# A change to a kernel

A Trainium2 kernel in raw Bass. Each change is traced through the code before it is run; then its result is given, and at the end why.

## The inputs

From the reference program:

~~~python
kernel_name = 'mk_xattn_ffn_d1_seqx_r8_1d90e1'
~~~

The reference program's inputs, by name, type and shape:

~~~text
x: float32 [4, 256, 256]
ctx_512: float32 [4, 256, 64]
mask_SxS2_bk1: bool [256, 256]
mask_BxS2_bf0: bool [4, 256]
L0_xattn_Wq: float32 [64, 64]
L0_xattn_bq: float32 [64]
L0_xattn_Wk: float32 [64, 64]
L0_xattn_bk: float32 [64]
L0_ffn_Wr: float32 [64, 256]
L0_ffn_router_bias: float32 [64]
L0_ffn_affinity: float32 [64, 4]
L0_ffn_te_W1: float32 [128, 256]
L0_ffn_te_b1: float32 [128]
L0_ffn_te_W2: float32 [4, 128]
L0_ffn_te_b2: float32 [4]
L0_ffn_Wg: float32 [64, 256, 64]
L0_ffn_Wu: float32 [64, 256, 64]
L0_ffn_Wd: float32 [64, 64, 256]
L0_ffn_Sg: float32 [2, 256, 256]
L0_ffn_Su: float32 [2, 256, 256]
L0_ffn_Sd: float32 [2, 256, 256]
~~~

## The kernel

This version passes the check below. Parts that the changes do not touch are left out, as marked.

~~~python
from contextlib import ExitStack
import concourse.bass as bass
from concourse import mybir
F32 = mybir.dt.float32
F16 = mybir.dt.float16
BF16 = mybir.dt.bfloat16
I32 = mybir.dt.int32
U32 = mybir.dt.uint32
U8 = mybir.dt.uint8
ALU = mybir.AluOpType
ACT = mybir.ActivationFunctionType
AX = mybir.AxisListType
P = 128
B, S, D = 4, 256, 256
H = 64
E, F, K, ND = 64, 64, 4, 4
NSH, HSH = 2, 256
N = B * S
NT = N // P
TPB = S // P
DC = D // P
HB = P // 2
NP = E // 2
OT = 16
MAXOV = 32
NG = 2 * MAXOV
ND2 = (NP + OT) // 2
SLOTS = (NP + MAXOV) * P
STEP = N
NJ = NT * K
GJ = 2 * K
BIG = 1e30
SENTINEL = -3e38
CHOSEN = 3e38
ROUND = 12582912.0
SKIP = 5001.0
EPS = 1e-5
XD = 3
XB = 2 * XD
YD = 3
GROUP_W = DC * 2 * F + D // 2
G0, G1 = 0, DC * 2 * F
MASK_BANK = (2, 3, 0, 1)
LG_BANK = (4, 6)
NC = 12
SORT_AT = 5
EARLY_SETS = 4
ADD_ORDER = ([(i, k) for k in range(3) for i in range(3)] + [(0, 3), (3, 0), (4, 0)] + [(3, 1), (4, 1), (5, 0)]
             + [(5, 1), (6, 0), (7, 0)] + [(1, 3), (2, 3), (3, 2), (3, 3), (4, 2), (4, 3), (5, 2), (5, 3),
                                           (6, 1), (6, 2), (6, 3), (7, 1), (7, 2), (7, 3)])
SET_START = (0, 9, 12, 15, 18)
UNIT_AFTER = (8, 13, 16, 20)
UNIT_AT = 11
SHARED_AFTER = (25, 27, 28, 30)
def last_add(i):
    return max(n for n, (tile, _) in enumerate(ADD_ORDER) if tile == i)
EARLY = 3
DRAIN_UNIT = EARLY + 1
UNIT_BANKS = ((0, 1), (2, 3), (4, 6), (6, 7), (6, 7), (2, 3), (0, 1), (2, 3))
NR = NJ // GJ
def build_xattn_moe(nc, x, proj, amask, kmask, router, task, b2, rbias, shared, w, out):
    z_dram = nc.dram_tensor("z_rows", (N, D), F32, kind="Internal").ap()
    y_dram = nc.dram_tensor("y_slots", (SLOTS, D), I32, kind="Internal").ap()
    with ExitStack() as ctx:
        def sb(name, shape, dt=F32):
            return ctx.enter_context(nc.sbuf_tensor(name, shape, dt))
        def sem(name):
            return ctx.enter_context(nc.semaphore(name))
        w_sb = sb("w_sb", [P, E, GROUP_W])
        wgu_v = w_sb[:, :, G0:G1].rearrange("p e (c n) -> p e c n", c=DC)
        shared_sb = sb("shared_sb", [P, NSH * 2 * DC * HSH + NSH * DC * D])
        sgu_sb = shared_sb[:, 0:NSH * 2 * DC * HSH].rearrange("p (i g c h) -> p i g c h", i=NSH, g=2, c=DC)
        sd_sb = shared_sb[:, NSH * 2 * DC * HSH:].rearrange("p (q d) -> p q d", d=D)
        proj_sb = sb("proj_sb", [P, N + 2 * H + 2])
        router_sb = sb("router_sb", [P, DC * E + DC * P + ND + 1])
        wr_sb = router_sb[:, 0:DC * E].rearrange("p (c e) -> p c e", c=DC)
        te1_sb = router_sb[:, DC * E:DC * (E + P)].rearrange("p (c j) -> p c j", c=DC)
        te2_sb = router_sb[:, DC * (E + P):DC * (E + P) + ND]
        b1_sb = router_sb[:, DC * (E + P) + ND:]
        aff_sb = sb("aff_sb", [ND, E])
        b2_sb = sb("b2_sb", [B, ND])
        rb_sb = sb("rb_sb", [P, E])
        amask_sb = sb("amask_sb", [P, TPB, S], U8)
        kmask_sb = sb("kmask_sb", [B, S], U8)
        xs = sb("xs", [P, NT, D])
        z = sb("z", [P, NT, D])
        zT = sb("zT", [P, DC, N])
        hsh = sb("hsh", [P, NSH * DC, N])
        qc = hsh[:, 0:2, :].rearrange("p a n -> p (a n)").rearrange("p (i d) -> p i d", d=D)
        qkT = sb("qkT", [P, 2, N])
        sgu_v = qkT[:, :, :].rearrange("p a (r n) -> p a r n", r=2)
        sc = sb("sc", [P, 2, TPB, S])
        amask_bf = z[:, 4, :].bitcast(BF16)
        kmask_bf = z[0:B, 6, 0:S // 2].bitcast(BF16)
        xg = sb("xg", [P, XB, D])
        xgT = sb("xgT", [P, 2, 2, DC, P])
        sg = sb("sg", [P, 2, 2, F])
        hh = sb("hh", [P, 2, 2, 2, F])
        hT = sb("hT", [P, 2, 2, P])
        ysb = sb("ysb", [P, YD, 2, D])
        tok_now = sb("tok_now", [P, 2], U32)
        ident = sb("ident", [P, P])
        ident_bf = sb("ident_bf", [P, P], BF16)
        ones_bf = sb("ones_bf", [P, P], BF16)
        tri = sb("tri", [P, P], BF16)
        tri_less = sb("tri_less", [E, E], BF16)
        lanes = sb("lanes", [P, P, GJ], F16)
        pair_lanes = sb("pair_lanes", [P, P, GJ], F16)
        e_step = sb("e_step", [1, E], BF16)
        tok_no = sb("tok_no", [P, NT])
        st = sb("st", [P, NT, 6])
        mv1 = sb("mv1", [P, NT, 2])
# ... lines 113 to 143 left out
        slot_h = sb("slot_h", [P, 2, NJ], F16)
        oh_lane = (sc[:, :, :, :].rearrange("p a c s -> p (a c s)").bitcast(F16)
                   .rearrange("p (n l j) -> p n l j", n=2, j=GJ))
        first_lane = (hsh[:, 2:4, :].rearrange("p a n -> p (a n)").bitcast(F16)
# ... lines 148 to 169 left out
        set_last = proj_sb[0:1, 864:868]
        set_i = proj_sb[0:1, 872:880].bitcast(I32).rearrange("o (a s) -> o a s", s=EARLY_SETS)
        last_slot = proj_sb[0:NJ, 880:881]
        zden = sb("zden", [P, 3, NT])
        wgt = sb("wgt", [P, NJ])
        banks = ctx.enter_context(nc.psum_tensor("pb", [P, 8, 512], F32))
        pb = [banks[:, i, :] for i in range(8)]
        ld_proj, ld_mask, ld_router = sem("ld_proj"), sem("ld_mask"), sem("ld_router")
        ld_task, ld_b2, ld_rb, ld_shared, ld_kmask = sem("ld_task"), sem("ld_b2"), sem("ld_rb"), sem("ld_shared"), sem("ld_kmask")
        ld_x = [sem(f"ld_x{b}") for b in range(B)]
        ld_w = [sem(f"ld_w{n}") for n in range(8)]
        ld_over = [sem(f"ld_over{n}") for n in range(OT // 2 + 1)]
        step_ok = sem("step_ok")
        const_ok, warm_ok, mask_bf, mask_ps = sem("const_ok"), sem("warm_ok"), sem("mask_bf"), sem("mask_ps")
        ident_ok = sem("ident_ok")
        proj_ps, qk_sb = sem("proj_ps"), sem("qk_sb")
        stat1, mv1_ok, var1, rstd1_ok, nmr1_ok, qc_ok = sem("stat1"), sem("mv1_ok"), sem("var1"), sem("rstd1_ok"), sem("nmr1_ok"), sem("qc_ok")
        score_ps, score_x, score_m, exp_ok = sem("score_ps"), sem("score_x"), sem("score_m"), sem("exp_ok")
        keep_ok, rinv_ok, x1_ok = sem("keep_ok"), sem("rinv_ok"), sem("x1_ok")
        stat2, mv2_ok, var2, rstd2_ok, nmr2_ok, z_ok = (
            sem("stat2"), sem("mv2_ok"), sem("var2"), sem("rstd2_ok"), sem("nmr2_ok"), sem("z_ok"))
        z_out = sem("z_out")
        zT_ps, zT_sb = sem("zT_ps"), sem("zT_sb")
        h1_ps, h1_ok, tl_ps, task_dve, task_exp, td_ps, tdT_ok = (
            sem("h1_ps"), sem("h1_ok"), sem("tl_ps"), sem("task_dve"), sem("task_exp"), sem("td_ps"), sem("tdT_ok"))
        logit_ps, lb_ok, top_ok, cut_ok, marked_ok, chosen_ok = (
            sem("logit_ps"), sem("lb_ok"), sem("top_ok"), sem("cut_ok"), sem("marked_ok"), sem("chosen_ok"))
        rank_ps, code_ok, code8_ok, code_step = sem("rank_ps"), sem("code_ok"), sem("code8_ok"), sem("code_step")
        count_ps, need_ok, base_ps, slot_ok = sem("count_ps"), sem("need_ok"), sem("base_ps"), sem("slot_ok")
        slot8_ok, slotf, onehot, valued, listed, tok_step = (
            sem("slot8_ok"), sem("slotf"), sem("onehot"), sem("valued"), sem("listed"), sem("tok_step"))
        cmp_ok, turns_step, expert_ps, at_ok = sem("cmp_ok"), sem("turns_step"), sem("expert_ps"), sem("at_ok")
        logit_sb, lmax_ok, lsub_ok, lexp_ok = sem("logit_sb"), sem("lmax_ok"), sem("lsub_ok"), sem("lexp_ok")
        unit_ps, unit_sb, unit_h = sem("unit_ps"), sem("unit_sb"), sem("unit_h")
        got = [sem(f"got{n}") for n in range(XB)]
        xT_ps, xT_sb, tok_set, gu_ps, silu_ok, h_ok, hT_ps, hT_sb, y_ps, y_sb = (
            sem("xT_ps"), sem("xT_sb"), sem("tok_set"), sem("gu_ps"), sem("silu_ok"), sem("h_ok"), sem("hT_ps"),
            sem("hT_sb"), sem("y_ps"), sem("y_sb"))
        zeroed = sem("zeroed")
        y_out = [sem(f"y_out{n}") for n in range(YD)]
        back = [sem(f"back{n}") for n in range(NC)]
        key_ok, sort_ok, last_ps, last_ok, row_ps, set_ok = (
            sem("key_ok"), sem("sort_ok"), sem("last_ps"), sem("last_ok"), sem("row_ps"), sem("set_ok"))
        mask_set, e_no_ok = sem("mask_set"), sem("e_no_ok")
        pick_ok, w_step = sem("pick_ok"), sem("w_step")
        down_ps, mixed, shared_in, out_ok = sem("down_ps"), sem("mixed"), sem("shared_in"), sem("out_ok")
        def x_rows(dram, b):
            return dram[b * S:(b + 1) * S, :].rearrange("(c p) d -> p c d", p=P)
        def turn_count(eng):
            eng.wait_ge(turns_step, 3)
            return eng.value_load(turns[0:1, 0:1], min_val=1, max_val=(MAXOV - OT) // 2)
        def y_buffer(n):
            b = n % NC
            return z[:, b, :] if b < NT else xg[:, 2 + b - NT, :]
        units = [(0, 0, 0), (0, 0, 1), (0, 1, 0), (1, 0, 0), (1, 1, 0), (0, 1, 1), (1, 0, 1), (1, 1, 1)]
        block = ctx.enter_context(nc.Block())
        @block.sync
        def _(sp):
            sp.dma_start(proj_sb[0:H, :], proj).then_inc(ld_proj, 16)
            sp.dma_start(xs[:, 0:TPB, :], x_rows(x, 0)).then_inc(ld_x[0], 16)
            for b in range(1, B):
                sp.dma_start(xs[:, TPB * b:TPB * (b + 1), :], x_rows(x, b)).then_inc(ld_x[b], 16)
            sp.dma_start(router_sb[:, :], router).then_inc(ld_router, 16)
            sp.dma_start(aff_sb[:, :], task).then_inc(ld_task, 16)
            sp.dma_start(b2_sb[:, :], b2.partition_broadcast(B)).then_inc(ld_b2, 16)
            sp.dma_start(rb_sb[:, :], rbias.partition_broadcast(P)).then_inc(ld_rb, 16)
            sp.dma_start(shared_sb[:, :], shared).then_inc(ld_shared, 16)
            def load_weights(n):
                sp.dma_start(w_sb[:, 8 * n:8 * (n + 1), :], w[8 * n:8 * (n + 1), :, :].rearrange("e p n -> p e n")).then_inc(ld_w[n], 16)
            for n in range(4):
                load_weights(n)
            for b in range(B):
                sp.wait_ge(z_ok, TPB * (b + 1))
                sp.dma_start(x_rows(z_dram, b), z[:, TPB * b:TPB * (b + 1), :]).then_inc(z_out, 16)
                load_weights(4 + b)
            def store(at, ring):
                return sp.dma_start(y_dram[at, :].rearrange("(i p) d -> p i d", p=P), ysb[:, ring, :, :].bitcast(I32))
            def experts_of(place):
                _, vals = nc.values_load_multi_w_load_instructions(
                    group_e[0:1, place], engines=[mybir.EngineType.SP], min_val=0, max_val=E - 1,
                    skip_runtime_bounds_check_because="VectorE has bounded the expert of every group by E - 1")
                return list(vals)
            def reload(entry, expert):
                return sp.dma_start(w_sb[:, entry, :], w[bass.ds(expert, 1), :, :].rearrange("o p n -> p (o n)"))
            n_turns = turn_count(sp)
            for d in range(ND2):
                sp.wait_ge(y_sb, d + 1)
                store(slice(2 * d * P, 2 * (d + 1) * P), d % YD).then_inc(y_out[d % YD], 16)
                if d == 0:
                    sp.wait_ge(at_ok, 2)
                if d < OT + 2 and d % 2 == 0:
                    pair = experts_of(slice(2 * d, 2 * d + 4))
                if d < OT + 2:
                    for h in range(2):
                        reload(2 * d + h, pair[2 * (d % 2) + h]).then_inc(ld_over[d // 2], 16)
            with sp.Fori(0, n_turns) as turn:
                sp.wait_ge(y_sb, turn + (ND2 + 1))
                store(bass.ds(turn * (2 * P) + 2 * ND2 * P, 2 * P), ND2 % YD).then_inc(y_out[ND2 % YD], 16)
                later = experts_of(bass.ds(turn * 4 + (2 * OT + 4), 4))
                for h in range(4):
                    reload(2 * OT + h, later[h]).then_inc(ld_over[OT // 2], 16)
            sp.wait_ge(mixed, last_add(0) + 1)
            sp.wait_ge(ld_over[OT // 2], n_turns * 64 + 64)
            for i in range(NT):
                sp.wait_ge(mixed, last_add(i) + 1)
                sp.wait_ge(shared_in, i + 1)
                sp.dma_start(out[i * P:(i + 1) * P, :], xs[:, i, :]).then_inc(out_ok, 16)
            sp.wait_ge(out_ok, 16 * NT)
        @block.gpsimd
        def _(pool):
# ... lines 280 to 324 left out
            for t in range(2 * ND2):
# ... lines 326 to 330 left out
                if t == NP:
                    pool.wait_ge(tok_step, 5)
                which = tok[:, t:t + 1] if t < NP else tok_over[:, t - NP:t - NP + 1]
                g.indirect_dma_start(xg[:, n, :], None, z_dram, bass.IndirectOffsetOnAxis(ap=which, axis=0),
                                     bounds_check=N - 1, oob_is_err=False).then_inc(got[n], 16)
            pool.wait_ge(xT_ps, ND2 - XD + 1)
            turn_no = ctx.enter_context(pool.register("turn_no"))
            pool.reg_mov(turn_no, 1)
            with pool.Fori(0, n_turns) as _:
                pool.wait_ge(tok_set, turn_no)
                pool.reg_add(turn_no, turn_no, 1)
                for i in range(2):
                    n = 2 * (ND2 % XD) + i
                    g.indirect_dma_start(xg[:, n, :], None, z_dram, bass.IndirectOffsetOnAxis(ap=tok_now[:, i:i + 1], axis=0),
                                         bounds_check=N - 1, oob_is_err=False).then_inc(got[n], 16)
            pool.wait_ge(set_ok, 5)
            sets_done = [pool.value_load(set_i[0:1, 1, early:early + 1], min_val=YD + 1, max_val=(NP + MAXOV) // 2 + YD)
                         for early in range(EARLY_SETS)]
            for n, (i, k) in enumerate(ADD_ORDER):
# ... lines 350 to 370 left out
                if n == NT:
                    pool.wait_ge(xT_ps, ND2)
                if n >= NC:
                    pool.wait_ge(mixed, n - NC + 1)
                j = i * K + k
                g.indirect_dma_start(y_buffer(n).bitcast(I32), None, y_dram,
                                     bass.IndirectOffsetOnAxis(ap=key_i[:, 1, j:j + 1].bitcast(U32), axis=0),
                                     bounds_check=bound, oob_is_err=False).then_inc(back[n % NC], 16)
        def evac_zT(act, b):
            act.wait_ge(zT_ps, b + 1)
            for c in range(DC):
                nc.scalar.activation(zT[:, c, b * S:(b + 1) * S], pb[b][:, c * S:(c + 1) * S], ACT.Identity,
                                     accum_out=zsum[:, c, b:b + 1]).then_inc(zT_sb, 1)
        @block.scalar
        def _(act):
# ... lines 386 to 392 left out
            def project(blk):
                act.wait_ge(proj_ps, blk + 1)
                for w in range(2):
                    a.activation(qkT[0:H, w, blk * 512:(blk + 1) * 512], pb[blk][w * H:(w + 1) * H, :], ACT.Identity,
                                 bias=proj_sb[0:H, N + 2 * H + w:N + 2 * H + w + 1]).then_inc(qk_sb, 1)
            def centre(b):
                act.wait_ge(nmr1_ok, b + 1)
                for i in range(TPB * b, TPB * (b + 1)):
                    a.activation(qc[:, i, :], xs[:, i, :], ACT.Identity, bias=nmr1[:, i:i + 1], scale=rstd1[:, i:i + 1]).then_inc(qc_ok, 1)
            def normalise(b):
                act.wait_ge(nmr2_ok, b + 1)
                for c in range(TPB):
                    i = TPB * b + c
                    a.activation(z[:, i, :], xs[:, i, :], ACT.Identity, bias=nmr2[:, i:i + 1], scale=rstd2[:, i:i + 1]).then_inc(z_ok, 1)
# ... lines 407 to 410 left out
            for b in range(B):
                for c in range(TPB):
                    i = TPB * b + c
                    act.wait_ge(score_m, i + 1)
                    a.activation(sc[:, b % 2, c, :], sc[:, b % 2, c, :], ACT.Exp, bias=smin[:, i:i + 1], scale=-1.0,
                                 accum_out=ssum[:, i:i + 1]).then_inc(exp_ok, 1)
                if b + 2 < B:
# ... lines 418 to 436 left out
            a.activation(logit[:, :, :], logit[:, :, :], ACT.Exp).then_inc(lexp_ok, 1)
            def unit(n):
                act.wait_ge(unit_ps, n + 1)
                if n >= 2:
                    act.wait_ge(unit_h, n - 1)
                gate_bank, up_bank = UNIT_BANKS[n]
                a.activation(sgu_v[:, 0, n % 2, :], pb[gate_bank][:, :], ACT.Silu).then_inc(unit_sb, 1)
                if n < EARLY:
                    a.activation(sgu_v[:, 1, n % 2, :], pb[up_bank][:, :], ACT.Identity).then_inc(unit_sb, 1)
            def value(r, of_tile, with_no, base):
                act.wait_ge(onehot, 2 * (base + r) + 1)
                for c in range(GJ // K):
                    i = r * GJ // K + c
                    a.activation(with_no[:, :, c * K:(c + 1) * K], of_tile[:, :, c * K:(c + 1) * K], ACT.Identity,
                                 scale=tok_no[:, i:i + 1]).then_inc(valued, 1)
            for r in range(NR):
                value(r, first_oh[:, 0, r, :, :], first_oh[:, 1, r, :, :], 0)
            for n in range(EARLY):
                unit(n)
            def gate(d, n):
                act.wait_ge(gu_ps, d + 1)
                a.activation(sg[:, n, :, :], pb[2 + n][:, 0:4 * F].rearrange("p (i f) -> p i f", i=2)[:, :, 0:F], ACT.Silu).then_inc(silu_ok, 1)
            def evac_hT(d, n):
                act.wait_ge(hT_ps, d + 1)
                a.activation(hT[:, n, :, :], pb[2 + n][:, 256:512].rearrange("p (i n) -> p i n", i=2), ACT.Identity).then_inc(hT_sb, 1)
            def evac_y(d, ring):
                act.wait_ge(y_ps, d + 1)
                for i in range(2):
                    ins = a.activation(ysb[:, ring, i, :].rearrange("p (h c) -> p h c", h=2), banks[:, 4:6, i * P:(i + 1) * P], ACT.Identity)
                ins.then_inc(y_sb, 1)
            def free_y(d):
                if d >= YD:
                    act.wait_ge(y_out[d % YD], 16 * (d // YD))
            n_turns = turn_count(act)
            for d in range(ND2):
                if d >= 2:
                    act.wait_ge(h_ok, d - 1)
                gate(d, d % 2)
                if d >= 1:
                    if d >= 3:
                        act.wait_ge(y_ps, d - 2)
                    evac_hT(d - 1, (d - 1) % 2)
                if d >= 2:
                    free_y(d - 2)
                    evac_y(d - 2, (d - 2) % YD)
                if d < NR:
                    if d >= 2:
                        act.wait_ge(listed, NR + d - 1)
                    value(d, oh_tile[:, d % 2, :, :], oh_val[:, d % 2, :, :], NR)
                if d == UNIT_AT + 7:
                    unit(EARLY)
            act.wait_ge(y_ps, ND2 - 2)
            evac_hT(ND2 - 1, (ND2 - 1) % 2)
            for d in range(ND2 - 2, ND2):
                free_y(d)
                evac_y(d, d % YD)
            with act.Fori(0, n_turns) as turn:
                d, n, ring = turn + ND2, ND2 % 2, ND2 % YD
                act.wait_ge(h_ok, d)
                gate(d, n)
                act.wait_ge(y_ps, d)
                evac_hT(d, n)
                act.wait_ge(y_out[ring], turn * 16 + 16 * (ND2 // YD))
                evac_y(d, ring)
                act.wait_ge(y_out[1], 16 * ((ND2 - 2) // YD + 1))
                act.wait_ge(y_out[2], 16 * ((ND2 - 3) // YD + 1))
            act.wait_ge(y_out[ND2 % YD], n_turns * 16 + 16 * (ND2 // YD))
            a.activation(warm[:, 1:2], warm[:, 0:1], ACT.Identity).then_inc(y_sb, YD)
            for n in range(EARLY + 1, len(units)):
                unit(n)
        @block.vector
        def _(dve):
            v = nc.vector
            v.memset(xg[:, :, :], 0.0).then_inc(zeroed, 1)
            v.memset(group_e[:, :], 0).then_inc(at_ok, 1)
            v.memset(tok_over[:, MAXOV:], 0).then_inc(tok_step, 1)
            def stats(b):
                t = slice(TPB * b, TPB * (b + 1))
                dve.wait_ge(ld_x[b], 16)
                for i in range(TPB * b, TPB * (b + 1)):
                    v.bn_stats(st[:, i, :], xs[:, i, :]).then_inc(stat1, 1)
                for i in range(TPB * b, TPB * (b + 1)):
                    dve.wait_ge(stat1, i + 1)
                    v.bn_aggr(mv1[:, i, :], st[:, i, :]).then_inc(mv1_ok, 1)
                dve.wait_ge(mv1_ok, TPB * (b + 1))
                v.tensor_scalar(veps[:, 0, t], mv1[:, t, 1], EPS, None, ALU.add).then_inc(var1, 1)
            def shift1(b):
                t = slice(TPB * b, TPB * (b + 1))
                dve.wait_ge(rstd1_ok, b + 1)
                v.scalar_tensor_tensor(nmr1[:, t], mv1[:, t, 0], -1.0, rstd1[:, t], ALU.mult, ALU.mult).then_inc(nmr1_ok, 1)
            def scores(b):
                sl = sc[:, b % 2, :, :]
                dve.wait_ge(score_ps, b + 1)
                dve.wait_ge(qc_ok, TPB * (b + 1))
                if b >= 2:
                    dve.wait_ge(x1_ok, TPB * (b - 1))
                v.scalar_tensor_tensor(sl, pb[4 + b][:, :].rearrange("p (c t) -> p c t", c=TPB), -(float(H) ** -0.5),
                                       qc[:, TPB * b:TPB * (b + 1), :], ALU.mult, ALU.mult).then_inc(score_x, 1)
                dve.wait_ge(score_x, b + 1)
                dve.wait_ge(mask_ps, b + 1)
                for c in range(TPB):
                    i = TPB * b + c
                    v.tensor_tensor_reduce(sc[:, b % 2, c, :], sc[:, b % 2, c, :], pb[MASK_BANK[b]][:, c * S:(c + 1) * S], 1.0, -SENTINEL,
                                           ALU.add, ALU.min, smin[:, i:i + 1]).then_inc(score_m, 1)
            def finish(b):
                t = slice(TPB * b, TPB * (b + 1))
                dve.wait_ge(exp_ok, TPB * (b + 1))
                v.scalar_tensor_tensor(skeep[:, t], smin[:, t], 0.5 * BIG, ssum[:, t], ALU.is_lt, ALU.mult).then_inc(keep_ok, 1)
                dve.wait_ge(keep_ok, b + 1)
                v.reciprocal(rinv[:, t], skeep[:, t]).then_inc(rinv_ok, 1)
                dve.wait_ge(rinv_ok, b + 1)
                for c in range(TPB):
                    i = TPB * b + c
                    v.scalar_tensor_tensor(xs[:, i, :], sc[:, b % 2, c, :], rinv[:, i:i + 1], xs[:, i, :],
                                           ALU.mult, ALU.add).then_inc(x1_ok, 1)
                if b == B - 1:
                    shift2(B - 2)
                for c in range(TPB):
                    i = TPB * b + c
                    dve.wait_ge(x1_ok, i + 1)
                    v.bn_stats(st[:, i, :], xs[:, i, :]).then_inc(stat2, 1)
                for c in range(TPB):
# ... lines 559 to 563 left out
            def shift2(b):
                t = slice(TPB * b, TPB * (b + 1))
                dve.wait_ge(rstd2_ok, b + 1)
                v.scalar_tensor_tensor(nmr2[:, t], mv2[:, t, 0], -1.0, rstd2[:, t], ALU.mult, ALU.mult).then_inc(nmr2_ok, 1)
# ... lines 568 to 634 left out
            def one_hot(r, of_tile, of_lane, lane_no, tile_0):
                cols, tiles = slice(r * GJ, (r + 1) * GJ), of_tile.shape[1]
                v.tensor_tensor(of_tile, lanes[:, tile_0:tile_0 + tiles, :],
                                slot_h[:, 1, cols].unsqueeze(1).broadcast_to([P, tiles, GJ]), ALU.is_equal).then_inc(onehot, 1)
                v.tensor_tensor(of_lane, lane_no[:, :, :],
                                slot_h[:, 0, cols].unsqueeze(1).broadcast_to([P, P, GJ]), ALU.is_equal).then_inc(onehot, 1)
            def tokens(dst, src, tiles, rounds, step):
                dve.wait_ge(listed, rounds)
                v.tensor_scalar(empty[:, 0:tiles], src, 0.0, SKIP, ALU.is_equal, ALU.mult).then_inc(tok_step, 1)
                dve.wait_ge(tok_step, step + 1)
                v.scalar_tensor_tensor(dst, src, -1.0, empty[:, 0:tiles], ALU.add, ALU.add).then_inc(tok_step, 1)
            def needs():
                dve.wait_ge(count_ps, 1)
                v.tensor_scalar(need[:, 0, :], pb[5][0:E, 0:P], float(HB), -HB + 0.5 * HB - 0.5, ALU.max, ALU.add).then_inc(need_ok, 1)
                dve.wait_ge(need_ok, 1)
                v.tensor_scalar(need[:, 1, :], need[:, 0, :], 1.0 / HB, ROUND, ALU.mult, ALU.add).then_inc(need_ok, 1)
                dve.wait_ge(need_ok, 2)
                v.tensor_scalar(need_bf[:, :], need[:, 1, :], -ROUND, None, ALU.add).then_inc(need_ok, 1)
# ... lines 653 to 681 left out
            def turn_numbers():
                dve.wait_ge(base_ps, 2)
                v.tensor_copy(cuml[:, :], pb[5][0:E, 256:257]).then_inc(cmp_ok, 1)
                v.tensor_scalar(turns_f[:, :], pb[5][0:1, 260:261], 0.25, 0.375 - OT / 2, ALU.mult, ALU.add).then_inc(turns_step, 1)
                dve.wait_ge(turns_step, 1)
                v.tensor_scalar(turns_f[:, :], turns_f[:, :], ROUND, -ROUND, ALU.add, ALU.add).then_inc(turns_step, 1)
                dve.wait_ge(turns_step, 2)
                v.tensor_scalar(turns[:, 0:1], turns_f[:, :], 1.0, None, ALU.max).then_inc(turns_step, 1)
                dve.wait_ge(cmp_ok, 1)
                v.tensor_scalar(cmp[:, :], lanes[0:E, 0:NG, 0], cuml[:, :], None, ALU.is_ge).then_inc(cmp_ok, 1)
            def group_experts():
                dve.wait_ge(expert_ps, 1)
                dve.wait_ge(at_ok, 1)
                v.tensor_scalar(group_e[:, 0:NG], pb[7][0:1, 0:NG], float(E - 1), None, ALU.min).then_inc(at_ok, 1)
# ... lines 696 to 702 left out
            def pick_choice(j):
                i = j // K
                if j >= 4:
                    dve.wait_ge(pick_ok, j - 3)
                v.scalar_tensor_tensor(junk[:, j % 4, :], e_no, slot_e[:, 1, j:j + 1], logit[:, i, :],
                                       ALU.is_equal, ALU.mult, accum_out=pick[:, j:j + 1]).then_inc(pick_ok, 1)
            def weights_of_choices():
                dve.wait_ge(pick_ok, NJ)
                pk = pick[:, :].rearrange("p (i k) -> p i k", k=K)
                v.tensor_reduce(zden[:, 1, :], pk, AX.X, ALU.add).then_inc(w_step, 1)
                dve.wait_ge(w_step, 2)
                v.scalar_tensor_tensor(zden[:, 2, :], zden[:, 0, :], 1e-8, zden[:, 1, :], ALU.mult, ALU.add).then_inc(w_step, 1)
                dve.wait_ge(w_step, 3)
                v.reciprocal(zden[:, 0, :], zden[:, 2, :]).then_inc(w_step, 1)
                dve.wait_ge(w_step, 4)
                v.tensor_tensor(wgt[:, :].rearrange("p (i k) -> p i k", k=K), pk,
                                zden[:, 0, :].unsqueeze(2).broadcast_to([P, NT, K]), ALU.mult).then_inc(w_step, 1)
            def unit(n):
                i, hc, blk = units[n]
                dve.wait_ge(unit_sb, 2 * n + 2 if n < EARLY else EARLY + n + 1)
                u = sgu_v[:, 1, n % 2, :] if n < EARLY else pb[UNIT_BANKS[n][1]][:, :]
                v.tensor_tensor(hsh[:, 2 * i + hc, blk * 512:(blk + 1) * 512], sgu_v[:, 0, n % 2, :], u,
                                ALU.mult).then_inc(unit_h, 1)
            def sort_keys():
                v.memset(keys[:, :, K:], SENTINEL).then_inc(key_ok, 1)
                v.tensor_tensor(slot_f[:, 5, :], slot_f[:, 3, :], slot_f[:, 4, :], ALU.add).then_inc(key_ok, 1)
                v.tensor_scalar(slot_f[:, 1, :], slot_f[:, 0, :], -1.0 / (HB * E), None, ALU.mult).then_inc(key_ok, 1)
                dve.wait_ge(key_ok, 3)
                v.scalar_tensor_tensor(keys[:, :, 0:K], slot_f[:, 5, :].rearrange("p (i k) -> p i k", k=K), -1.0,
                                       slot_f[:, 1, :].rearrange("p (i k) -> p i k", k=K), ALU.mult, ALU.add).then_inc(key_ok, 1)
                dve.wait_ge(key_ok, 4)
                for i in range(NT):
                    v.max(sorted8[:, i, :], keys[:, i, :]).then_inc(sort_ok, 1)
            def split_keys():
                dve.wait_ge(sort_ok, NT)
                dve.wait_ge(e_no_ok, 1)
                v.tensor_scalar(key_i[:, 0, :].rearrange("p (i k) -> p i k", k=K), sorted8[:, :, 0:K], -float(E), None, ALU.mult).then_inc(key_ok, 1)
                dve.wait_ge(key_ok, 5)
                v.tensor_scalar(key_i[:, 2, :], key_i[:, 0, :], E - 1, None, ALU.bitwise_and).then_inc(key_ok, 1)
                v.tensor_scalar(key_i[:, 1, :], key_i[:, 0, :], 6, None, ALU.logical_shift_right).then_inc(key_ok, 1)
                dve.wait_ge(key_ok, 7)
                v.tensor_copy(slot_e, key_i[:, 1:3, :]).then_inc(sort_ok, 1)
            def last_slots():
                dve.wait_ge(last_ps, 1)
                v.tensor_reduce(last_slot, pb[7][0:NJ, 0:P], AX.X, ALU.max).then_inc(last_ok, 1)
            def set_turns():
                dve.wait_ge(row_ps, 1)
                dve.wait_ge(set_ok, 1)
                v.tensor_tensor(set_max, set_mask,
                                pb[7][0:1, P:P + NJ].unsqueeze(1).broadcast_to([1, EARLY_SETS, NJ]), ALU.add).then_inc(set_ok, 1)
                dve.wait_ge(set_ok, 2)
                v.tensor_reduce(set_last, set_max, AX.X, ALU.max).then_inc(set_ok, 1)
                dve.wait_ge(set_ok, 3)
                v.tensor_scalar(set_i[:, 0, :], set_last, float((YD + 1) * 2 * P), None, ALU.add).then_inc(set_ok, 1)
                dve.wait_ge(set_ok, 4)
                v.tensor_scalar(set_i[:, 1, :], set_i[:, 0, :], 8, None, ALU.logical_shift_right).then_inc(set_ok, 1)
            n_turns = turn_count(dve)
            for n in range(EARLY - 1):
                unit(n)
            def evac_xT(d, n):
                dve.wait_ge(xT_ps, d + 1)
                v.tensor_copy(xgT[:, n, :, :, :].rearrange("p i c n -> p (i c n)"), pb[n][:, :]).then_inc(xT_sb, 1)
            def hidden(d, n):
                dve.wait_ge(silu_ok, d + 1)
                up = pb[2 + n][:, 0:4 * F].rearrange("p (i f) -> p i f", i=2)[:, :, F:2 * F]
                for k in range(2):
                    ins = v.tensor_tensor(hh[:, n, :, k, :], sg[:, n, :, :], up, ALU.mult)
                ins.then_inc(h_ok, 1)
            evac_xT(0, 0)
            unit(EARLY - 1)
            evac_xT(1, 1)
            for d in range(ND2):
# ... lines 775 to 808 left out
                if d == UNIT_AT + 8:
                    unit(EARLY)
            with dve.Fori(0, n_turns) as turn:
                d, n = turn + ND2, ND2 % 2
# ... lines 813 to 817 left out
            def add_choice(n):
                i, k = ADD_ORDER[n]
                earlier = [m for m in range(n) if ADD_ORDER[m][0] == i]
                dve.wait_ge(back[n % NC], 16 * (n // NC + 1))
                if earlier:
                    dve.wait_ge(mixed, earlier[-1] + 1)
                if n == NJ - 1:
                    dve.wait_ge(shared_in, NT)
                j = i * K + k
                v.scalar_tensor_tensor(xs[:, i, :], y_buffer(n), wgt[:, j:j + 1], xs[:, i, :], ALU.mult, ALU.add).then_inc(mixed, 1)
            def add_shared(i):
                dve.wait_ge(down_ps, 2 * (i // 2) + 2)
                dve.wait_ge(mixed, min(last_add(i) + 1, NJ - 1))
                v.tensor_tensor(xs[:, i, :], pb[4 + i // 2][:, i % 2 * D:(i % 2 + 1) * D], xs[:, i, :], ALU.add).then_inc(shared_in, 1)
            dve.wait_ge(w_step, 5)
            for n in range(NJ):
                add_choice(n)
                if n in UNIT_AFTER:
                    unit(EARLY + 1 + UNIT_AFTER.index(n))
                if n in SHARED_AFTER:
                    at = SHARED_AFTER.index(n)
                    add_shared(2 * at)
                    add_shared(2 * at + 1)
        @block.tensor
        def _(pe):
            t = nc.tensor
            pe.wait_ge(ld_proj, 16)
            for blk in range(2):
                t.matmul(pb[blk][:, :], proj_sb[0:H, N:N + 2 * H], proj_sb[0:H, blk * 512:(blk + 1) * 512],
                         start=True, stop=True).then_inc(proj_ps, 1)
            for b in range(B):
                pe.wait_ge(qk_sb, 2 * (b // 2 + 1))
                for c in range(TPB):
                    q0 = b * S + c * P
                    ins = t.matmul(pb[4 + b][:, c * S:(c + 1) * S], qkT[0:H, 0, q0:q0 + P], qkT[0:H, 1, b * S:(b + 1) * S],
                                   start=True, stop=True)
                ins.then_inc(score_ps, 1)
                if b == 0:
                    pe.wait_ge(ident_ok, 2)
                    pe.wait_ge(mask_bf, 2)
                t.matmul(pb[MASK_BANK[b]][:, :], ident_bf[:, :], amask_bf, start=True, stop=False, skip_group_check=True)
                t.matmul(pb[MASK_BANK[b]][:, :].rearrange("p (c s) -> p c s", c=TPB), ident_bf[0:B, b:b + 1].broadcast_to([B, P]),
                         kmask_bf.unsqueeze(1).broadcast_to([B, TPB, S]), start=False, stop=True,
                         skip_group_check=True).then_inc(mask_ps, 1)
            pe.wait_ge(const_ok, 9)
            def logits(b):
                pe.wait_ge(zT_sb, DC * (b + 1))
                if b == 0:
                    pe.wait_ge(ld_router, 16)
                if b % 2 == 0:
                    pe.wait_ge(score_x, LG_BANK[b // 2] - 3)
                for c in range(TPB):
                    i = TPB * b + c
                    for h in range(DC):
                        t.matmul(pb[LG_BANK[b // 2]][:, i % 4 * E:(i % 4 + 1) * E], zT[:, h, i * P:(i + 1) * P], wr_sb[:, h, :],
                                 start=(i % 4 == 0 and h == 0), stop=False, skip_group_check=True)
            def unit(n, g, halves=(0, 1)):
                i, hc, blk = units[n]
                if n == 0 and g == 0 and 0 in halves:
                    pe.wait_ge(ld_shared, 16)
                if n >= EARLY + 2:
                    pe.wait_ge(unit_h, n - 1)
                for h in halves:
                    ins = t.matmul(pb[UNIT_BANKS[n][g]][:, :], sgu_sb[:, i, g, h, hc * P:(hc + 1) * P],
                                   zT[:, h, blk * 512:(blk + 1) * 512], start=(h == 0), stop=(h == DC - 1),
                                   skip_group_check=True)
                if g and 1 in halves:
                    ins.then_inc(unit_ps, 1)
            for b in range(B):
                pe.wait_ge(z_ok, TPB * (b + 1))
                pe.wait_ge(score_m, TPB * (MASK_BANK.index(b) + 1))
                for h in range(DC):
                    for c in range(TPB):
                        i = TPB * b + c
                        ins = t.transpose(pb[b][:, h * S + c * P:h * S + (c + 1) * P], z[:, i, h::DC], ident[:, :])
                ins.then_inc(zT_ps, 1)
                if b >= 1:
                    logits(b - 1)
            pe.wait_ge(zT_sb, DC * B)
            pe.wait_ge(score_x, B)
            for h in range(DC):
                ins = t.matmul(pb[5][:, 0:B], te1_sb[:, h, :], zsum[:, h, :], start=(h == 0), stop=(h == DC - 1))
            ins.then_inc(h1_ps, 1)
            pe.wait_ge(h1_ok, 1)
            t.matmul(pb[5][0:B, 16:16 + ND], h1[:, :], te2_sb, start=True, stop=True).then_inc(tl_ps, 1)
            logits(B - 1)
            pe.wait_ge(task_dve, 5)
            t.transpose(pb[5][0:ND, 32:32 + B], tl[:, 2, :], ident[0:B, 0:B]).then_inc(td_ps, 1)
            pe.wait_ge(tdT_ok, 1)
            pe.wait_ge(ld_task, 16)
            for b in range(B):
                ins = t.matmul(pb[LG_BANK[b // 2]][:, b % 2 * TPB * E:(b % 2 + 1) * TPB * E].rearrange("p (i e) -> p i e", e=E),
                               tdT[:, b:b + 1].broadcast_to([ND, P]), aff_sb[:, :].unsqueeze(1).broadcast_to([ND, TPB, E]),
                               start=False, stop=(b % 2 == 1), skip_group_check=True)
                if b % 2:
                    ins.then_inc(logit_ps, 1)
            unit(0, 0, (0,))
            pe.wait_ge(step_ok, 1)
            pe.wait_ge(score_x, B)
            t.matmul(pb[7][:, :].rearrange("p (i e) -> p i e", e=E), ones_bf[0:1, :],
                     e_step[:, :].unsqueeze(1).broadcast_to([1, NT, E]), start=True, stop=False, skip_group_check=True)
            pe.wait_ge(chosen_ok, 2)
            t.matmul(pb[7][:, :], tri[:, :], chosen[:, :, :].rearrange("p i e -> p (i e)"), start=False, stop=False, skip_group_check=True)
            for i in range(NT - 1):
                ins = t.matmul(pb[7][:, (i + 1) * E:].rearrange("p (i e) -> p i e", e=E), ones_bf[:, :],
                               chosen[:, i, :].unsqueeze(1).broadcast_to([P, NT - 1 - i, E]),
                               start=False, stop=(i == NT - 2), skip_group_check=True)
            ins.then_inc(rank_ps, 1)
            pe.wait_ge(logit_sb, 2)
            for i in range(NT):
                ins = t.matmul(pb[5][0:E, 0:P], chosen[:, i, :], ones_bf[:, :], start=(i == 0), stop=(i == NT - 1))
            ins.then_inc(count_ps, 1)
            unit(0, 0, (1,))
            unit(0, 1)
            def list_tokens(r, with_no, of_lane, base, col):
                pe.wait_ge(onehot, 2 * (base + r + 1))
                pe.wait_ge(valued, 2 * (base + r + 1))
                for j in range(GJ):
                    ins = t.matmul(pb[6][:, col:col + with_no.shape[1]], of_lane[:, :, j], with_no[:, :, j],
                                   start=(r == 0 and j == 0), stop=(r == NR - 1 and j == GJ - 1), skip_group_check=True)
                ins.then_inc(listed, 1)
            for r in range(NR):
# ... lines 940 to 946 left out
            t.matmul(pb[5][0:1, 260:261], need_bf[:, 0:1], ones_bf[0:E, 0:1], start=True, stop=True,
                     skip_group_check=True).then_inc(base_ps, 1)
            unit(1, 0)
            unit(1, 1)
            def split_x(d, n, ring):
                for i in range(2):
                    for h in range(DC):
                        ins = t.transpose(pb[n][:, (i * DC + h) * P:(i * DC + h + 1) * P], xg[:, 2 * ring + i, h::DC], ident[:, :])
                ins.then_inc(xT_ps, 1)
            def gate_up(d, n, entry):
                for i in range(2):
                    for c in range(DC):
                        for h in range(2):
                            own = slice(h * HB, (h + 1) * HB)
                            ins = t.matmul(pb[2 + n][own, i * 2 * F:(i + 1) * 2 * F], xgT[:, n, i, c, own], wgu_v[:, entry + 2 * i + h, c, :],
                                           start=(c == 0), stop=(c == DC - 1), skip_group_check=True)
                ins.then_inc(gu_ps, 1)
            def turn_h(d, n):
                for i in range(2):
                    ins = t.transpose(pb[2 + n][:, 256 + i * P:256 + (i + 1) * P], hh[:, n, i, :, :].rearrange("p k f -> p (k f)"), ident[:, :])
                ins.then_inc(hT_ps, 1)
            def down(d, n, entry):
                for i in range(2):
                    for h in range(2):
                        own = slice(h * HB, (h + 1) * HB)
                        for r in range(2):
                            rows = slice(r * HB, (r + 1) * HB)
                            ins = t.matmul(pb[4 + r][own, i * P:(i + 1) * P], hT[rows, n, i, own], w_sb[rows, entry + 2 * i + h, G1:],
                                           start=True, stop=True, skip_group_check=True)
                ins.then_inc(y_ps, 1)
            def entry_of(d):
                return 4 * d if d < NP // 2 else 4 * d - 2 * NP
            def x_here(d):
                for i in range(2):
                    pe.wait_ge(got[2 * (d % XD) + i], 16 * (d // XD + 1))
            pe.wait_ge(tok_step, 3)
            unit(2, 0)
            unit(2, 1)
            n_turns = turn_count(pe)
            pe.wait_ge(unit_sb, 4)
# ... lines 987 to 989 left out
            split_x(1, 1, 1)
            pe.wait_ge(unit_h, EARLY)
            for d in range(ND2):
                pe.wait_ge(xT_sb, d + 1)
                if d >= 2:
                    pe.wait_ge(hT_sb, d - 1)
                if d < NP // 2:
                    if d % 2 == 0:
                        pe.wait_ge(ld_w[d // 2], 16)
                else:
                    pe.wait_ge(ld_over[d - NP // 2], 64)
                gate_up(d, d % 2, entry_of(d))
                if d >= 1:
                    pe.wait_ge(h_ok, d)
                    turn_h(d - 1, (d - 1) % 2)
                if d + 2 < ND2:
                    x_here(d + 2)
                    split_x(d + 2, d % 2, (d + 2) % XD)
                else:
                    if d == ND2 - 2:
                        pe.wait_ge(unit_h, DRAIN_UNIT)
                    unit(DRAIN_UNIT, 0, (d - ND2 + 2,))
                if d >= 2:
                    pe.wait_ge(hT_sb, d - 1)
                    if d >= 3:
                        pe.wait_ge(y_sb, d - 2)
                    down(d - 2, d % 2, entry_of(d - 2))
                if d == 0:
                    pe.wait_ge(cmp_ok, 2)
                    pe.wait_ge(slot_ok, 1)
                    t.matmul(pb[7][0:1, 0:NG], ones_bf[0:E, 0:1], cmp[:, :], start=True, stop=True,
                             skip_group_check=True).then_inc(expert_ps, 1)
                if 1 <= d <= NR:
                    list_tokens(d - 1, oh_val[:, (d - 1) % 2, :, :], oh_lane[:, (d - 1) % 2, :, :], NR, 192)
                if d == UNIT_AT:
                    pe.wait_ge(tok_step, 5)
                    pe.wait_ge(set_ok, 2)
                if UNIT_AT <= d < UNIT_AT + 8 and (d - UNIT_AT) % 2 == 0:
                    unit(EARLY, (d - UNIT_AT) // 4, ((d - UNIT_AT) // 2 % 2,))
                if d == SORT_AT + 2:
                    pe.wait_ge(sort_ok, NT + 1)
                    t.transpose(pb[7][0:NJ, 0:P], slot_e[:, 0, :], ident[:, :]).then_inc(last_ps, 1)
                if d == SORT_AT + 4:
                    pe.wait_ge(last_ok, 1)
                    t.matmul(pb[7][0:1, P:P + NJ], last_slot, ident[0:NJ, 0:NJ], start=True, stop=True,
                             skip_group_check=True).then_inc(row_ps, 1)
            unit(DRAIN_UNIT, 1, (0,))
            pe.wait_ge(h_ok, ND2)
            turn_h(ND2 - 1, (ND2 - 1) % 2)
            unit(DRAIN_UNIT, 1, (1,))
            for d in range(ND2 - 2, ND2):
                pe.wait_ge(hT_sb, d + 1)
                pe.wait_ge(y_sb, d)
                down(d, d % 2, entry_of(d))
            with pe.Fori(0, n_turns) as turn:
                d, n = turn + ND2, ND2 % 2
                for i in range(2):
                    pe.wait_ge(got[2 * (ND2 % XD) + i], turn * 16 + 16 * (ND2 // XD + 1))
                pe.wait_ge(xT_sb, d)
                split_x(d, n, ND2 % XD)
                pe.wait_ge(ld_over[OT // 2], turn * 64 + 64)
                pe.wait_ge(hT_sb, d)
                pe.wait_ge(xT_sb, d + 1)
                gate_up(d, n, 2 * OT)
                pe.wait_ge(h_ok, d + 1)
                turn_h(d, n)
                pe.wait_ge(turns_step, 3)
                pe.wait_ge(hT_sb, d + 1)
                pe.wait_ge(y_sb, d)
                down(d, n, 2 * OT)
            end = n_turns + ND2
            pe.wait_ge(xT_sb, end)
            pe.wait_ge(hT_sb, end)
            def shared_out(i):
                for q in range(NSH * DC):
                    ins = t.matmul(pb[4 + i // 2][:, i % 2 * D:(i % 2 + 1) * D], hsh[:, q, i * P:(i + 1) * P], sd_sb[:, q, :],
                                   start=(q == 0), stop=(q == NSH * DC - 1), skip_group_check=True)
                ins.then_inc(down_ps, 1)
            for n in range(DRAIN_UNIT + 1, len(units)):
                unit(n, 0)
                unit(n, 1)
            pe.wait_ge(unit_h, 5)
            pe.wait_ge(y_sb, end)
            for i in range(NT // 2):
                shared_out(i)
            pe.wait_ge(unit_h, len(units))
            for i in range(NT // 2, NT):
                shared_out(i)
def kernel(x, ctx_512, mask_SxS2_bk1, mask_BxS2_bf0, L0_xattn_Wq, L0_xattn_bq, L0_xattn_Wk, L0_xattn_bk,
           L0_ffn_Wr, L0_ffn_router_bias, L0_ffn_affinity, L0_ffn_te_W1, L0_ffn_te_b1, L0_ffn_te_W2,
           L0_ffn_te_b2, L0_ffn_Wg, L0_ffn_Wu, L0_ffn_Wd, L0_ffn_Sg, L0_ffn_Su, L0_ffn_Sd):
    import numpy as np
    import concourse.bacc as bacc
    from concourse.bass_utils import run_bass_kernel_spmd
    def by_feature(w):
        return w.reshape(P, DC, -1)
    sgu = np.stack([np.stack([by_feature(L0_ffn_Sg[i]), by_feature(L0_ffn_Su[i])], 1) for i in range(NSH)], 1)
    sd = L0_ffn_Sd.reshape(NSH * DC, P, D).transpose(1, 0, 2)
    arrays = {
        "x": x.reshape(N, D),
        "proj": np.concatenate([ctx_512.reshape(N, H).T, L0_xattn_Wq.T, L0_xattn_Wk.T,
                                L0_xattn_bq[:, None], L0_xattn_bk[:, None]], 1),
        "amask": mask_SxS2_bk1,
        "kmask": mask_BxS2_bf0,
        "router": np.concatenate([by_feature(L0_ffn_Wr.T).reshape(P, -1), by_feature(L0_ffn_te_W1.T).reshape(P, -1),
                                  L0_ffn_te_W2.T, L0_ffn_te_b1[:, None]], 1),
        "task": L0_ffn_affinity.T,
        "b2": L0_ffn_te_b2,
        "rbias": L0_ffn_router_bias,
        "shared": np.concatenate([sgu.reshape(P, -1), sd.reshape(P, -1)], 1),
        "w": np.concatenate([np.stack([L0_ffn_Wg.reshape(E, P, DC, F), L0_ffn_Wu.reshape(E, P, DC, F)], 3).reshape(E, P, -1),
                             L0_ffn_Wd.reshape(E, F, 2, D // 2).transpose(0, 2, 1, 3).reshape(E, P, -1)], 2),
    }
    arrays = {k: np.ascontiguousarray(v) for k, v in arrays.items()}
    nc = bacc.Bacc("TRN2", target_bir_lowering=False, num_devices=1)
    aps = {k: nc.dram_tensor(f"in_{k}", v.shape, mybir.dt.from_np(v.dtype), kind="ExternalInput").ap() for k, v in arrays.items()}
    out = nc.dram_tensor("out", (N, D), F32, kind="ExternalOutput").ap()
    build_xattn_moe(nc, *aps.values(), out)
    r = run_bass_kernel_spmd(nc, [{f"in_{k}": v for k, v in arrays.items()}], core_ids=[0])
    return r.results[0]["out"].reshape(B, S, D)
~~~

## The check

Each version is built for the chip and then run in the instruction-level simulator with its race detector on. The run must end, and the outputs must be finite and agree with the reference within bounds. A version can fail by a data race, a semaphore race, a deadlock, NaN or inf, wrong values, a read of memory that it has not written, or a refusal by the build. The simulator fills memory that was never written with NaN and refuses most reads of bytes that still belong to an earlier tile. The race detector takes semaphore waits and drains, with what follows from them, as order. Queue order serves between TensorE's matmuls and transposes, except in the row-tile case below; on another engine it does not order a compute instruction's write after an earlier compute instruction's read, whatever the distance. It also counts as data races, when nothing orders them, two engines on one PSUM bank and 32-partition quadrant, reads included; two matmuls from different row tiles of one tiling mode into one bank and quadrant; and two Pool instructions in which different Q7 cores both read or both write the same 16 partitions, the cores being counted from each operand's start partition. A wait on an engine's compute instruction covers its earlier compute instructions. Most reads of SBUF or PSUM bytes last written under another tensor's name are refused, padding included.

## Change 1, to the kernel above

~~~diff
--- before.py
+++ after.py
@@ -42,7 +42,7 @@
 G0, G1 = 0, DC * 2 * F
 MASK_BANK = (2, 3, 0, 1)
 LG_BANK = (4, 6)
-NC = 12
+NC = NT + 8
 SORT_AT = 5
 EARLY_SETS = 4
 ADD_ORDER = ([(i, k) for k in range(3) for i in range(3)] + [(0, 3), (3, 0), (4, 0)] + [(3, 1), (4, 1), (5, 0)]
@@ -56,7 +56,8 @@
     return max(n for n, (tile, _) in enumerate(ADD_ORDER) if tile == i)
 EARLY = 3
 DRAIN_UNIT = EARLY + 1
-UNIT_BANKS = ((0, 1), (2, 3), (4, 6), (6, 7), (6, 7), (2, 3), (0, 1), (2, 3))
+LOOP_UNIT = DRAIN_UNIT + 1
+UNIT_BANKS = ((0, 1), (2, 3), (4, 6), (6, 7), (6, 7), (1, 3), (0, 2), (6, 7))
 NR = NJ // GJ
 def build_xattn_moe(nc, x, proj, amask, kmask, router, task, b2, rbias, shared, w, out):
     z_dram = nc.dram_tensor("z_rows", (N, D), F32, kind="Internal").ap()
@@ -220,7 +221,9 @@
             return eng.value_load(turns[0:1, 0:1], min_val=1, max_val=(MAXOV - OT) // 2)
         def y_buffer(n):
             b = n % NC
-            return z[:, b, :] if b < NT else xg[:, 2 + b - NT, :]
+            if b < NT:
+                return z[:, b, :]
+            return xg[:, 2 + b - NT, :] if b < NT + 4 else sc[:, (b - NT - 4) // 2, b % 2, :]
         units = [(0, 0, 0), (0, 0, 1), (0, 1, 0), (1, 0, 0), (1, 1, 0), (0, 1, 1), (1, 0, 1), (1, 1, 1)]
         block = ctx.enter_context(nc.Block())
         @block.sync
@@ -500,9 +503,10 @@
                 evac_y(d, ring)
                 act.wait_ge(y_out[1], 16 * ((ND2 - 2) // YD + 1))
                 act.wait_ge(y_out[2], 16 * ((ND2 - 3) // YD + 1))
+            unit(DRAIN_UNIT)
             act.wait_ge(y_out[ND2 % YD], n_turns * 16 + 16 * (ND2 // YD))
             a.activation(warm[:, 1:2], warm[:, 0:1], ACT.Identity).then_inc(y_sb, YD)
-            for n in range(EARLY + 1, len(units)):
+            for n in range(LOOP_UNIT, len(units)):
                 unit(n)
         @block.vector
         def _(dve):
@@ -875,13 +879,15 @@
                 i, hc, blk = units[n]
                 if n == 0 and g == 0 and 0 in halves:
                     pe.wait_ge(ld_shared, 16)
-                if n >= EARLY + 2:
-                    pe.wait_ge(unit_h, n - 1)
+                if n == LOOP_UNIT + 2 and g == 0:
+                    pe.wait_ge(unit_h, DRAIN_UNIT + 1)
                 for h in halves:
                     ins = t.matmul(pb[UNIT_BANKS[n][g]][:, :], sgu_sb[:, i, g, h, hc * P:(hc + 1) * P],
                                    zT[:, h, blk * 512:(blk + 1) * 512], start=(h == 0), stop=(h == DC - 1),
                                    skip_group_check=True)
-                if g and 1 in halves:
+                    if n == LOOP_UNIT + 1 and g == 0 and h == 0:
+                        ins.then_inc(unit_ps, 1)
+                if n != LOOP_UNIT and g and 1 in halves:
                     ins.then_inc(unit_ps, 1)
             for b in range(B):
                 pe.wait_ge(z_ok, TPB * (b + 1))
@@ -1047,10 +1053,12 @@
                     pe.wait_ge(got[2 * (ND2 % XD) + i], turn * 16 + 16 * (ND2 // XD + 1))
                 pe.wait_ge(xT_sb, d)
                 split_x(d, n, ND2 % XD)
+                unit(LOOP_UNIT, 0)
                 pe.wait_ge(ld_over[OT // 2], turn * 64 + 64)
                 pe.wait_ge(hT_sb, d)
                 pe.wait_ge(xT_sb, d + 1)
                 gate_up(d, n, 2 * OT)
+                unit(LOOP_UNIT, 1)
                 pe.wait_ge(h_ok, d + 1)
                 turn_h(d, n)
                 pe.wait_ge(turns_step, 3)
@@ -1065,7 +1073,7 @@
                     ins = t.matmul(pb[4 + i // 2][:, i % 2 * D:(i % 2 + 1) * D], hsh[:, q, i * P:(i + 1) * P], sd_sb[:, q, :],
                                    start=(q == 0), stop=(q == NSH * DC - 1), skip_group_check=True)
                 ins.then_inc(down_ps, 1)
-            for n in range(DRAIN_UNIT + 1, len(units)):
+            for n in range(LOOP_UNIT + 1, len(units)):
                 unit(n, 0)
                 unit(n, 1)
             pe.wait_ge(unit_h, 5)
~~~

### Trace

1. The diff, hunk by hunk.
 - `NC = NT + 8` gives 16 gather buffers instead of 12. It sizes `back[]`, `n % NC` and the wait `mixed >= n - NC + 1`.
 - `LOOP_UNIT = 5`. Unit 5's banks become (1, 3), unit 6's (0, 2), unit 7's (6, 7).
 - `y_buffer` sends b = 12..15 to `sc[:, (b - 12) // 2, b % 2, :]`.
 - ScalarE runs `unit(DRAIN_UNIT)` right after its turn loop, before the `y_out` wait and the `warm` activation. The tail loop starts at 5.
 - The TensorE `unit` drops the wait `unit_h >= n - 1` for n >= 5 and waits `unit_h >= 5` for unit 7 only. Unit 5 increments nothing. The first matmul of unit 6 gains one `unit_ps` increment.
 - The TensorE turn loop issues `unit(5, 0)` after `split_x` and `unit(5, 1)` after `gate_up`. The tail loop starts at 6.

2. Shapes of the new buffers. b = 12, 13, 14, 15 give `sc` indices (0,0), (0,1), (1,0), (1,1). `sc` is [P, 2, 2, 256] F32, so each slice is [128, 256] F32, the same as `z[:, b, :]`, and it bitcasts to I32 the same way. b = 8..11 still give `xg[2..5]`. The turn loop gathers into `xg[0]` and `xg[1]`, since 24 % 3 = 0. No index leaves a tensor.

3. Are the bytes of `sc` still in use when gathers 12..15 land? `oh_lane` is a view of the whole of `sc`: 2 x 128 x 8 F16 is 4096 bytes per partition, equal to 2 x 2 x 256 x 4. Its readers are the matmuls of `list_tokens(d - 1, ...)` for d = 1..4. The pool program reaches n = 8 with `pool.wait_ge(xT_ps, ND2)`, that is 24. Split 23 is issued at d = 21, long after d = 4 on the same engine, and a wait on it covers the earlier matmuls. VectorE's writes of `oh_lane` precede those matmuls through `onehot`. The older reads and writes of `sc` (scores, exp, residual) precede VectorE's `oh_lane` writes: `exp_ok` was awaited by `finish`, and VectorE's earlier instructions are covered by `onehot`. The view is of the same tensor, so the name matches too. Other views may stand among the left-out lines (113 to 169); the printed lines show none later in `sc`.

4. Buffer reuse with NC = 16. Gather n = 16 uses buffer 0 and waits `mixed >= 1`, which add 0 supplies; n = 31 uses buffer 15 and waits `mixed >= 16`. VectorE waits `back[n % 16] >= 16 * (n // 16 + 1)`: 16 for n = 0..15 and 32 for n = 16..31. The second increment on a semaphore starts only after the first consumer has finished, so no wait can be met by the wrong DMA. Four more semaphores bring the count to around 150, under the 256 on the core, of which some are reserved.

5. Does issuing gathers earlier let one read `y_dram` too soon? The `mixed` wait never stated that a slot had been stored; that job belongs to the set waits (`SET_START`, `sets_done`), whose use lies in left-out lines 350 to 370. `SET_START` and `EARLY_SETS` are unchanged and do not depend on NC. Nothing printed ties store readiness to the old number 12.

6. Bank 1 in the turn loop. The loop's own traffic has n = 0: `split_x` in bank 0, gate, up and hT in bank 2, `down` in banks 4 and 5. On turn 0 the order is `pe.wait_ge(xT_sb, 24)`, `split_x` into bank 0, then unit 5's gate into bank 1. Bank 1's last reader is `evac_xT(23, 1)`, which makes `xT_sb` 24. On later turns nobody else touches bank 1, and TensorE rewrites it in queue order with `start` on h = 0, so a middle or last turn leaves the same product. `turns` is at least 1 by `ALU.max`, so unit 5 is computed at least once.

7. Bank 3 in the turn loop. Its earlier users are gate 23, hidden 23 and `evac_hT(23)`. `unit(5, 1)` follows `pe.wait_ge(hT_sb, 24)`, which the last of them supplies; hidden 23 was already awaited by `pe.wait_ge(h_ok, ND2)`, and gate 23 precedes hidden. Both unit matmuls use all 128 rows of the array, so two row tiles do not meet in these banks. The bank is free.

8. Unit 6 in banks 0 and 2, with its wait removed. Before it stand `pe.wait_ge(xT_sb, end)` and `pe.wait_ge(hT_sb, end)`, end being n_turns + 24. The first covers the last copy out of bank 0. The second covers the last hT copy out of bank 2, with the gate before it on ScalarE and hidden before `turn_h`. The old `unit_h` wait guarded other bank assignments.

9. Unit 7 in banks 6 and 7. Unit 4 occupies them: ScalarE reads 6, VectorE reads 7. TensorE waits `unit_h >= 5`, incremented by VectorE's unit 4, which itself waited `unit_sb >= 3 + 4 + 1 = 8`, so ScalarE's read is also done. `shared_out` for tiles 4..7 writes banks 6 and 7 only after `unit_h >= 8`; tiles 0..3 write banks 4 and 5 after `y_sb >= end`. Ordered.

10. `unit_ps` values. Units 0..4 reach 5. Unit 5 adds none; unit 6's gate matmul at h = 0 makes 6, its up matmul at h = 1 makes 7, unit 7 makes 8. ScalarE's `unit(5)` waits 6. Does that increment prove unit 5 finished? It sits on a later TensorE instruction, and the Trainium skill's TensorE page says matmuls start and complete in program order, so yes. VectorE's read of bank 3 follows through `unit_sb` 9. `ins` at h = 0 carries one increment only, since the second `if` requires g = 1.

11. `unit(DRAIN_UNIT)` moved ahead on ScalarE. It waits `unit_ps >= 5`, given just before the TensorE loop, and `unit_h >= 3`, given by VectorE's unit 2 early on. It writes `sgu_v[:, 0, 0, :]`, last read by unit 2, which is covered by that wait. Unit 5 writes slot 1 after `unit_h >= 4`, unit 6 slot 0 after 5, unit 7 slot 1 after 6. `unit_sb` still steps 8, 9, 10, 11.

12. Could the new orders form a cycle? `warm`, which adds YD to `y_sb` so the pool's set waits can finish, now follows unit 4 on ScalarE; unit 4 needs nothing from the gathers. TensorE stops at unit 7 for `unit_h` 5, which needs adds 0..8, hence gathers, stores and `warm`, none of which needs unit 7. Unit 6's first matmul, which releases ScalarE's unit 5, is issued before that stop. VectorE's unit 5 after add 13 and unit 6 after add 16 then have `unit_ps` 6 and 7; unit 7 after add 20 has 8. `add_shared` after adds 25 and later finds `down_ps`, since tiles 4..7 wait only for unit 7. No cycle.

13. Concurrent banks at the tail. ScalarE's unit 5 reads bank 1 and VectorE's unit 4 reads bank 7 while TensorE writes 0 and 2. VectorE's unit 5 reads 3. ScalarE's unit 6 reads 0 while TensorE may write 6, 7, 4 and 5. No two engines share a bank without a wait.

14. Weighing. No printed line yields a fault. The riskiest new access is the gather into `sc`, closed by `pool.wait_ge(xT_ps, ND2)` after the last `list_tokens`; an unseen view of `sc` is the remaining doubt. The new bank uses are closed by the `xT_sb`, `hT_sb` and `unit_h` waits, and the deferred increment by in-order matmul completion. The forecast is that the version passes.

Verdict before the run: it passes the check (chance of passing: 83 in 100).

### Result

The version passed the check. It also gave the right result on a Trainium2 chip.

## Why change 1 passed

A near version failed with a data race:

~~~text
PsumBankConflict: PSUM bank conflict (core 0): DVE READ(pb) and the earlier PE WRITE(pb) both use PSUM bank 0, partitions 0-31, and nothing orders them: the earlier instruction is PE instruction #699 and engine DVE is only synchronized with PE instructions through #697.
Prior Instruction I-2997 :  PE Matmult out=[dt.float32@pb_set:[[4096, 128], [1, 512]]] in=[dt.float32@zT_set+1536:[[2048, 128], [1, 512]], dt.float32@shared_sb_set+384:[[3072, 128], [1, 128]]] start_tensor_calc=False stop_tensor_calc=True tile_size=(128, 128) tile_position=(0, 0) 
[cut]
~~~

From that version to this one:

~~~diff
--- before.py
+++ after.py
@@ -58,5 +58,5 @@
 DRAIN_UNIT = EARLY + 1
 LOOP_UNIT = DRAIN_UNIT + 1
-UNIT_BANKS = ((0, 1), (2, 3), (4, 6), (6, 7), (6, 7), (0, 2), (1, 3), (6, 7))
+UNIT_BANKS = ((0, 1), (2, 3), (4, 6), (6, 7), (6, 7), (1, 3), (0, 2), (6, 7))
 NR = NJ // GJ
 def build_xattn_moe(nc, x, proj, amask, kmask, router, task, b2, rbias, shared, w, out):
~~~

The change could most easily have broken in TensorE's turn loop, where `unit(LOOP_UNIT, 0)` now follows `split_x(d, n, ND2 % XD)`. There n is `ND2 % 2` = 0, so the transposes land in bank 0 and `gate_up` in bank 2. The entry `(1, 3)` in `UNIT_BANKS` puts unit 5 in two banks this traffic leaves alone. `xT_sb` and `hT_sb` at 24 show that banks 1 and 3 have been read out.

The near version gave unit 5 `(0, 2)`. The message's writer has `zT_set+1536` (half 1, block 1) and `shared_sb_set+384` (i = 0, gate, half 1, hc = 1): unit 5's second gate matmul, PE #699. VectorE was synchronised only through #697, likely the last transpose of `split_x`, which carries `xT_ps`. The bank 0 read is likely `evac_xT`, whose loop call is left out. On that reading, the unit also overwrites the transposed rows.

Moving unit 6 to `(0, 2)` is safe because it starts after `pe.wait_ge(xT_sb, end)` and `pe.wait_ge(hT_sb, end)`.

The deciding rule is in the Trainium skill's PSUM page and the message: two engines must not use one bank and quadrant unordered. No chip run of the near version is shown.

The trace in hindsight. Steps 6 and 7 decided it: they list the loop's traffic in banks 0, 2, 4 and 5, and tie banks 1 and 3 to `xT_sb` 24 and `hT_sb` 24. Step 8 closes unit 6's banks, and step 10 the deferred `unit_ps` increment; its values 6, 7 and 8 recount correctly.

Step 3 rested partly on left-out lines for other views of `sc`, and step 5 on the left-out set waits before the gathers. The pass settles both doubts for this run.

To carry over. When matmuls are moved into a loop that already passes PSUM banks between engines, list the banks that loop writes and reads, and give the moved work others or a wait on the last reader of each bank it reuses.
